# Final combine of the routed expert outputs: last four-tile group split between Vector and GpSimd, with finer output stores

A Trainium2 kernel in raw Bass, reviewed for correctness before it was run.

## The reference

~~~python
import numpy as np
import jax
import jax.numpy as jnp
def _softmax(x, axis=-1):
    return jax.nn.softmax(x, axis=axis)
def _gelu(x):
    return jax.nn.gelu(x, approximate=True)
def _silu(x):
    return jax.nn.silu(x)
def _sigmoid(x):
    return jax.nn.sigmoid(x)
def _layernorm(x, axis=-1, eps=1e-05):
    m = jnp.mean(x, axis=axis, keepdims=True)
    v = jnp.var(x, axis=axis, keepdims=True)
    return (x - m) / jnp.sqrt(v + eps)
def _scatter_add(tgt, idx, src, axis=0):
    return tgt.at[idx].add(src)
def _segment_sum(src, seg, n):
    return jax.ops.segment_sum(src, seg, n)
kernel_name = 'mk_xattn_ffn_d1_seqx_r4_502e00'
def setup_inputs(seed: int=0):
    np.random.seed(seed)
    _w = jnp.asarray
    def _rec_inputs():
        import jax
        import jax.numpy as jnp
        _rk = jax.random.key(seed)
        x = 7.22e-05 + 1 * jax.random.normal(jax.random.fold_in(_rk, 1), (2, 1024, 256), jnp.float32)
        _lenS = 1024 - jax.random.randint(jax.random.fold_in(_rk, 7), (2,), 0, max(1, 1024 // 4) + 1, jnp.int32)
        _lenS2 = 154 - jax.random.randint(jax.random.fold_in(_rk, 8), (2,), 0, max(1, 154 // 4) + 1, jnp.int32)
        _ctx_1024P = jax.random.normal(jax.random.fold_in(_rk, 11), (2, 16, 256), jnp.float32)
        _ctx_1024c = jax.random.dirichlet(jax.random.fold_in(_rk, 511), 0.3 * jnp.ones((16,), jnp.float32), (2, 154))
        _ctx_1024t = jnp.einsum('bsk,bkd->bsd', _ctx_1024c, _ctx_1024P)
        _ctx_1024t = _ctx_1024t * jax.lax.rsqrt(jnp.mean(jnp.square(_ctx_1024t)) + 1e-12) * 0.953939
        ctx_1024 = -1.52775e-05 + 0.999936 * (_ctx_1024t + 0.3 * jax.random.normal(jax.random.fold_in(_rk, 611), (2, 154, 256), jnp.float32))
        _validS = jnp.arange(1024)[None, :] < _lenS[:, None]
        _validS2 = jnp.arange(154)[None, :] < _lenS2[:, None]
        _causal = jnp.tril(jnp.ones((1024, 1024), dtype=bool))
        mask_BxSxS2_bk0 = jnp.logical_not(jnp.broadcast_to(_validS2[:, None, :], (2, 1024, 154)))
        return (x, ctx_1024, mask_BxSxS2_bk0)
    x, ctx_1024, mask_BxSxS2_bk0 = _rec_inputs()
    def _L0_xattn_setup():
        import jax, jax.numpy as jnp
        import numpy as np
        B, TQ, TK, D, ATTN = (16, 128, 512, 256, 256)
        key = jax.random.key(seed)
        k1, k2, k3, k4 = jax.random.split(key, 4)
        dec_out = jax.random.normal(k1, (B, TQ, D), dtype=jnp.float32)
        enc_out = jax.random.normal(k2, (B, TK, D), dtype=jnp.float32)
        enc_mask = jax.random.randint(k3, (B, TQ, TK), 0, 2) == 1
        W_attn = jax.random.normal(k4, (ATTN, 2 * D), dtype=jnp.float32) * (np.sqrt(6.0) * np.sqrt(6.0 / (2 * D + ATTN)))
        return {'dec_out': dec_out, 'enc_out': enc_out, 'enc_mask': enc_mask, 'W_attn': W_attn}
    _L0_xattn_all = _L0_xattn_setup()
    _L0_xattn_in = {k: v for k, v in _L0_xattn_all.items() if k in ('W_attn',)}
    del _L0_xattn_all
    def _L0_ffn_setup():
        import jax, jax.numpy as jnp
        import numpy as np
        D = 256
        H = 256
        E = 8
        K = 2
        I = 2 * 256
        ROUTE_SCALE = 1.0
        key = jax.random.key(seed)
        ks = jax.random.split(key, 12)
        s = lambda *sh: 1.0 / np.sqrt(sh[-1])
        return {'x': jax.random.normal(ks[0], (1, 512, D), jnp.float32), 'gate_w': jax.random.normal(ks[1], (E, D), jnp.float32) * s(E, D), 'w1': jax.random.normal(ks[2], (E, H, D), jnp.float32) * s(H, D), 'b1': jax.random.normal(ks[3], (E, H), jnp.float32) * 0.01, 'w2': jax.random.normal(ks[4], (E, D, H), jnp.float32) * s(D, H), 'b2': jax.random.normal(ks[5], (E, D), jnp.float32) * 0.01, 'w3': jax.random.normal(ks[6], (E, H, D), jnp.float32) * s(H, D), 'b3': jax.random.normal(ks[7], (E, H), jnp.float32) * 0.01, 'sw1': jax.random.normal(ks[8], (I, D), jnp.float32) * s(I, D), 'sw2': jax.random.normal(ks[9], (I, D), jnp.float32) * s(I, D), 'sw3': jax.random.normal(ks[10], (D, I), jnp.float32) * s(D, I)}
    _L0_ffn_all = _L0_ffn_setup()
    _L0_ffn_in = {k: v for k, v in _L0_ffn_all.items() if k in ('gate_w', 'w1', 'b1', 'w2', 'b2', 'w3', 'b3', 'sw1', 'sw2', 'sw3')}
    del _L0_ffn_all
    return {'x': x, 'ctx_1024': ctx_1024, 'mask_BxSxS2_bk0': mask_BxSxS2_bk0, 'L0_xattn_W_attn': _L0_xattn_in['W_attn'], 'L0_ffn_gate_w': _L0_ffn_in['gate_w'], 'L0_ffn_w1': _L0_ffn_in['w1'], 'L0_ffn_b1': _L0_ffn_in['b1'], 'L0_ffn_w2': _L0_ffn_in['w2'], 'L0_ffn_b2': _L0_ffn_in['b2'], 'L0_ffn_w3': _L0_ffn_in['w3'], 'L0_ffn_b3': _L0_ffn_in['b3'], 'L0_ffn_sw1': _L0_ffn_in['sw1'], 'L0_ffn_sw2': _L0_ffn_in['sw2'], 'L0_ffn_sw3': _L0_ffn_in['sw3']}
def reference(x, ctx_1024, mask_BxSxS2_bk0, L0_xattn_W_attn, L0_ffn_gate_w, L0_ffn_w1, L0_ffn_b1, L0_ffn_w2, L0_ffn_b2, L0_ffn_w3, L0_ffn_b3, L0_ffn_sw1, L0_ffn_sw2, L0_ffn_sw3):
    import jax
    import jax.numpy as jnp
    def _L0_xattn_ref(dec_out, enc_out, enc_mask, W_attn):
        import jax, jax.numpy as jnp
        import numpy as np
        B, TQ, TK, D, ATTN = (16, 128, 512, 256, 256)
        attn = jnp.einsum('bqd,bkd->bqk', dec_out, enc_out)
        attn = jnp.where(enc_mask, -jnp.inf, attn)
        attn = jax.nn.softmax(attn, axis=2)
        context = jnp.einsum('bqk,bkd->bqd', attn, enc_out)
        cat = jnp.concatenate([context, dec_out], axis=2)
        output = jnp.einsum('bqf,af->bqa', cat, W_attn)
        return output
    def _L0_ffn_ref(x, gate_w, w1, b1, w2, b2, w3, b3, sw1, sw2, sw3):
        import jax, jax.numpy as jnp
        import numpy as np
        D = 256
        H = 256
        E = 8
        K = 2
        I = 2 * 256
        ROUTE_SCALE = 1.0
        B, S, _ = x.shape
        xt = x.reshape(-1, D)
        logits = xt @ gate_w.T
        scores = jax.nn.softmax(logits.astype(jnp.float32), axis=-1)
        top_vals, idx = jax.lax.top_k(scores, K)
        weights = jnp.take_along_axis(scores, idx, axis=1).astype(x.dtype) * ROUTE_SCALE
        xs = xt[:, None, :] * weights[:, :, None]
        y = jnp.zeros_like(xt)
        for e in range(E):
            mask = (idx == e).astype(x.dtype)
            h = jax.nn.silu(jnp.einsum('tkd,hd->tkh', xs, w1[e]) + b1[e])
            x2 = jnp.einsum('tkh,dh->tkd', h, w2[e]) + b2[e]
            x3 = jnp.einsum('tkd,hd->tkh', xs, w3[e]) + b3[e]
            y = y + jnp.sum(x2 * x3 * mask[:, :, None], axis=1)
        z = jax.nn.silu(xt @ sw1.T) * (xt @ sw2.T) @ sw3.T
        return (y + z).reshape(B, S, D)
    x = x + _L0_xattn_ref(_layernorm(x, axis=-1), ctx_1024, mask_BxSxS2_bk0, L0_xattn_W_attn)
    x = x + _L0_ffn_ref(_layernorm(x, axis=-1), L0_ffn_gate_w, L0_ffn_w1, L0_ffn_b1, L0_ffn_w2, L0_ffn_b2, L0_ffn_w3, L0_ffn_b3, L0_ffn_sw1, L0_ffn_sw2, L0_ffn_sw3)
    return x
_drawn_inputs = setup_inputs
def setup_inputs(seed=0):
    import zlib
    import numpy as np
    out = dict(_drawn_inputs(seed))
    spreads = {}
    factors = {'L0_ffn_gate_w': 2.896, 'L0_ffn_b1': 64.0, 'L0_ffn_b2': 37.698, 'L0_ffn_b3': 64.0}
    for name, (base, spread) in spreads.items():
        noise = np.random.default_rng([zlib.crc32(name.encode()), seed]).standard_normal(out[name].shape)
        drawn = base * np.exp(spread * noise) if base else spread * noise
        out[name] = jnp.asarray(drawn.astype(out[name].dtype))
    for name, factor in factors.items():
        out[name] = (out[name] * factor).astype(out[name].dtype)
    return out
~~~

## The kernel before

This version passed the check below.

Parts that the change does not touch are left out, as marked.

~~~python
from contextlib import ExitStack
import concourse.bass as bass
from concourse import mybir
F32 = mybir.dt.float32
F32R = mybir.dt.float32r
BF16 = mybir.dt.bfloat16
I32 = mybir.dt.int32
U8 = mybir.dt.uint8
ALU = mybir.AluOpType
ACT = mybir.ActivationFunctionType
X = mybir.AxisListType.X
P = 128
B, S, D = 2, 1024, 256
KEYS = 154
T = B * S
NT = T // P
TB = NT // B
DC = D // P
LATE = (12, 13, 14)
NOW = NT - len(LATE)
NE, TOP = 8, 2
H = 256
FI = 512
REGION = T + P
FILLER = NE * REGION
ROW = D + 4
NCONST = 17
MAXT = (T * TOP + NE * (P - 1)) // P
SKIP = 1 << 20
EPS = 1e-5
NEG = -3.0e38
def bass_xattn_moe(nc, x, enc_t, mask, w_ctx, w_dec, gate_t, sw12, sw3, w13, w2, bias, out):
    ctx = ExitStack()
    with ctx:
        def sb(name, shape, dt=F32):
            return ctx.enter_context(nc.sbuf_tensor(name, shape, dt))
        def bank(name):
            return ctx.enter_context(nc.psum_tensor(name, [P, 512], F32))
        def sem(name):
            return ctx.enter_context(nc.semaphore(name))
        sorted_rows = nc.dram_tensor("sorted_rows", [FILLER + P, ROW], F32, kind="Internal").ap()
        expert_out = nc.dram_tensor("expert_out", [TOP * T, D], F32, kind="Internal").ap()
        x_all = sb("x_all", [P, NT, D])
        w13_hi = sb("w13_hi", [P, NE, DC, 2 * H], F32R)
        w13_lo = sb("w13_lo", [P, NE, DC, 2 * H], F32R)
# ... lines 46 to 77 left out
        upto = sb("upto", [1, NE, NE])
        st1 = sb("st1", [P, TB, 6])
        mv1 = sb("mv1", [P, NT, 2])
        ve1 = sb("ve1", [P, NT])
# ... lines 82 to 167 left out
        s_slo = sem("setup_lo")
        s_pad = sem("enc_padded")
        s_ehi = sem("expert_w_hi")
        s_elo = sem("expert_w_lo")
        s_w7 = sem("expert7_loaded")
        s_lhi = sem("late_w_hi")
        s_llo = sem("late_w_lo")
        s_ew = sem("encW_product")
        s_ewh = sem("encW_hi")
        s_ewl = sem("encW_lo")
        s_bn1, s_mv1, s_ve1, s_rs1, s_xn = sem("ln1_stats"), sem("ln1_mv"), sem("ln1_ve"), sem("ln1_rstd"), sem("xn_ready")
        s_bn2, s_mv2, s_ve2, s_rs2, s_xn2 = sem("ln2_stats"), sem("ln2_mv"), sem("ln2_ve"), sem("ln2_rstd"), sem("xn2_ready")
        s_t1, s_xh, s_xl = sem("xT_psum"), sem("xT_hi_ready"), sem("xT_lo_ready")
        s_s, s_sm, s_nm, s_ex, s_rc, s_p = sem("scores"), sem("scores_masked"), sem("negmax_ready"), sem("exp_done"), sem("prcp_ready"), sem("probs_ready")
        s_tp, s_ph, s_pl = sem("pT_psum"), sem("pT_hi_ready"), sem("pT_lo_ready")
        s_o, s_x1 = sem("attn_out"), sem("x1_ready")
        s_t2, s_x2h, s_x2l = sem("x2T_psum"), sem("x2T_hi_ready"), sem("x2T_lo_ready")
        s_gl, s_lg = sem("gate_logits"), sem("logits_copied")
        s_g, s_th, s_gs = sem("ffn_g"), sem("tanh_done"), sem("gsil_ready")
        s_u, s_h = sem("ffn_u"), sem("hidden_ready")
        s_ht, s_hh, s_hl = sem("hT_psum"), sem("hT_hi_ready"), sem("hT_lo_ready")
        s_z, s_zd = sem("ffn_z"), sem("z_added")
        s_rt = sem("route_step")
        s_ps = sem("place_step")
        s_lc = sem("route_shifted")
        s_re = sem("route_exp")
        s_mem = sem("members_ready")
        s_rk = sem("ranks")
        s_rr = sem("ranks_read")
        s_wr = sem("weights_ready")
        s_pos = sem("pos_ready")
        s_row = sem("rows_scaled")
        s_dst = sem("row_destinations")
        s_sc = [sem(f"rows_scattered{k}") for k in range(4)]
        s_tb = sem("table_step")
        s_tab = sem("table_ready")
        s_fill = sem("filler_written")
        s_rin = [sem(f"rin{k}_loaded") for k in range(4)]
        s_te, s_eh, s_el = sem("eT_psum"), sem("eT_hi_ready"), sem("eT_lo_ready")
        s_up, s_ub, s_si = sem("e_up"), sem("e_biased"), sem("e_silu")
        s_the, s_heh, s_hel = sem("ehT_psum"), sem("ehT_hi_ready"), sem("ehT_lo_ready")
        s_ix = sem("dest_rows_copied")
        s_dn, s_yb, s_yo = sem("e_down"), sem("e_y_biased"), sem("e_y_ready")
        s_ys = [sem(f"y_scattered{k}") for k in range(4)]
        s_c = [sem(f"comb{k}_loaded") for k in range(3)]
        s_c1, s_c2 = sem("comb_first"), sem("comb_done")
        s_out = sem("out_stored")
        s_pv, s_pp, s_pg, s_pa = sem("passed_dve"), sem("passed_pe"), sem("passed_pool"), sem("passed_act")
        block = ctx.enter_context(nc.Block())
        def apart(engine, passed):
            engine.sem_inc(passed, 1)
        def fill(engine, experts):
            engine.wait_ge(s_tab, 1)
            for e in experts:
                r = engine.value_load(fill_i[0:1, e:e + 1], min_val=e * REGION, max_val=e * REGION + T)
                engine.dma_start(sorted_rows[bass.ds(r, P), :], fill_blk[:]).then_inc(s_fill, 16)
        def past_int(i, n):
            return isinstance(i, int) and i >= n
        def past(i, n):
            return not isinstance(i, int) or i >= n
        def tile(t, i):
            if isinstance(i, int):
                return t[:, i, :]
            return t[:, bass.ds(i, 1), :].rearrange("p a d -> p (a d)")
        RSTEPS = 15
        NSET = 5
        wctx_hi = hT_hi[:, :, :].rearrange("p a b -> p (a b)").rearrange("p (c n) -> p c n", c=DC)
        wctx_lo = hT_lo[:, :, :].rearrange("p a b -> p (a b)").rearrange("p (c n) -> p c n", c=DC)
        def setup_parts(n):
            raw = stage[:, n % 2, :]
            if n == 0:
                r = raw[:, 0:B * DC * KEYS].rearrange("p (b c k) -> p b c k", b=B, c=DC)
                return [(r[:, b], encT_hi[:, b, :, 0:KEYS], encT_lo[:, b, :, 0:KEYS]) for b in range(B)]
            if n == 1:
                return [(raw[:, 0:512].rearrange("p (c n) -> p c n", c=DC), wctx_hi, wctx_lo),
                        (raw[:, 512:1024].rearrange("p (c n) -> p c n", c=DC), wdec_hi, wdec_lo)]
            if n < 4:
                return [(raw, sw12_hi[:, n - 2, :], sw12_lo[:, n - 2, :])]
            return [(raw, sw3_hi[:, :, :].rearrange("p c n -> p (c n)"), sw3_lo[:, :, :].rearrange("p c n -> p (c n)"))]
        def setup_lo(engine, n):
            engine.wait_ge(s_shi, n + 1)
            for raw, hi, lo in setup_parts(n):
                mm = engine.tensor_tensor(lo, raw, hi.bitcast(F32), ALU.subtract)
            mm.then_inc(s_slo, 1)
        def w13_raw():
            return stage[:, 1, :]
        def w2_raw():
            return stage[:, 0, 0:DC * D]
        def flat(t, e):
            return t[:, bass.ds(e, 1), :, :].rearrange("p a c n -> p (a c n)")
        def comb(c):
            return bias_all[:, :, :].rearrange("p e n -> p (e n)").rearrange("p (k s t d) -> p k s t d", k=3, s=TOP, t=4)[:, c % 3]
        w13_raw7 = [xn[:, :, :].rearrange("p a d -> p (a d)"), probs[:, :, :].rearrange("p a d -> p (a d)")]
        w2_raw7 = mask_words[:, 0:DC * D]
        @block.sync
        def _(sp):
            xv = x.rearrange("b (p t) d -> p b t d", t=TB)
            sp.dma_start(x_all[:, 0:2, :], xv[:, 0, 0:2, :]).then_inc(s_x[0], 16)
            sp.dma_start(stage[:, 0, 0:B * DC * KEYS].rearrange("p (b c k) -> p b c k", b=B, c=DC),
                         enc_t.rearrange("b (c p) k -> p b c k", p=P)).then_inc(s_ld[0], 16)
            sp.dma_start(stage[:, 1, 0:512].rearrange("p (c n) -> p c n", c=DC), w_ctx.rearrange("(c p) n -> p c n", p=P)).then_inc(s_ld[1], 16)
            for c in range(DC):
                sp.wait_ge(s_slo, c + 1)
                sp.dma_start(stage[:, c, :], sw12[c * P:(c + 1) * P, :]).then_inc(s_ld[c], 16)
            sp.dma_start(x_all[:, TB:NT, :], xv[:, 1]).then_inc(s_x[2], 16)
            sp.wait_ge(s_slo, 3)
            sp.dma_start(stage[:, 0, :].rearrange("p (c n) -> p c n", n=D), sw3.rearrange("(c p) n -> p c n", p=P)).then_inc(s_ld[0], 16)
            def load_w13(e):
                sp.dma_start(w13_raw().rearrange("p (c n) -> p c n", c=DC), w13.rearrange("e (c p) n -> p e c n", p=P)[:, bass.ds(e, 1)].rearrange("p a c n -> p (a c) n")).then_inc(s_ld[1], 16)
            def load_w2(e):
                sp.dma_start(w2_raw().rearrange("p (c n) -> p c n", c=DC), w2.rearrange("e (c p) n -> p e c n", p=P)[:, bass.ds(e, 1)].rearrange("p a c n -> p (a c) n")).then_inc(s_ld[0], 16)
            sp.wait_ge(s_slo, 4)
            load_w13(0)
            sp.wait_ge(s_slo, 5)
            load_w2(0)
            with sp.Fori(1, 6) as e:
                sp.wait_ge(s_elo, 2 * e - 1)
                load_w13(e)
                sp.wait_ge(s_elo, 2 * e)
                load_w2(e)
            sp.dma_start(bias_all[:, :, :].rearrange("p e n -> p (e n)"), bias.rearrange("e n -> (e n)").partition_broadcast(P)).then_inc(s_bias, 16)
            sp.wait_ge(s_elo, 11)
            load_w13(6)
            sp.wait_ge(s_elo, 12)
            load_w2(6)
            sp.dma_start(sorted_rows[FILLER:FILLER + P, :], fill_blk[:]).then_inc(s_fill, 16)
            sp.wait_ge(s_tp, NT)
            for c in range(DC):
                sp.dma_start(w13_raw7[c], w13[7, c * P:(c + 1) * P, :]).then_inc(s_w7, 16)
            sp.dma_start(w2_raw7.rearrange("p (c n) -> p c n", c=DC), w2[7].rearrange("(c p) n -> p c n", p=P)).then_inc(s_w7, 16)
            fill(sp, range(0, NE // 2))
            sp.wait_ge(s_fill, 16 * (NE + 1))
            sp.wait_ge(s_tab, 3)
            for k in range(4):
                sp.wait_ge(s_sc[k], 16 * NT // 2)
            def load_rows(j, k, reuse):
                if reuse is not None:
                    sp.wait_ge(s_ix, reuse)
                r = sp.value_load(trow_i[0:1, bass.ds(j, 1)], min_val=0, max_val=FILLER)
                sp.dma_start(rin[:, k, :], sorted_rows[bass.ds(r, P), :]).then_inc(s_rin[k], 16)
            for j in range(4):
                load_rows(j, j, None)
            with sp.Fori(1, 9) as q:
                for k in range(4):
                    load_rows(4 * q + k, k, 4 * q + k - 3)
            for j in range(36, MAXT):
                load_rows(j, j % 4, j - 3)
            for k in range(4):
                sp.wait_ge(s_ys[k], 16 * len(range(k, MAXT, 4)))
            yv = expert_out.rearrange("(s b p t) d -> p s b t d", s=TOP, b=B, t=TB)
            ov = out.rearrange("b (p t) d -> p b t d", t=TB)
            def load_comb(c):
                for s in range(TOP):
                    sp.dma_start(comb(c)[:, s], yv[:, s, c // 2, (c % 2) * 4:(c % 2) * 4 + 4, :]).then_inc(s_c[c % 3], 16)
            sp.wait_ge(s_yb, MAXT)
            for c in range(3):
                load_comb(c)
            sp.wait_ge(s_c2, 1)
            load_comb(3)
            for c in range(4):
                sp.wait_ge(s_c2, c + 1)
                sp.dma_start(ov[:, c // 2, (c % 2) * 4:(c % 2) * 4 + 4, :], x_all[:, 4 * c:4 * c + 4, :]).then_inc(s_out, 16)
            sp.wait_ge(s_out, 64)
        @block.tensor
        def _(pe):
            def three(o, lh, ll, rh, rl, start, stop):
                pe.matmul(o, lh, rh, start=start, stop=False)
                pe.matmul(o, lh, rl, start=False, stop=False)
                return pe.matmul(o, ll, rh, start=False, stop=stop)
            def enc_w():
                pe.wait_ge(s_pad, 2)
                for b in range(B):
                    for k in range(2):
                        o = [psG, psU][b][:, k * D:(k + 1) * D]
                        for c in range(DC):
                            ks = slice(k * P, (k + 1) * P)
                            mm = three(o, encT_hi[:, b, c, ks], encT_lo[:, b, c, ks], wctx_hi[:, c], wctx_lo[:, c], c == 0, c == DC - 1)
                    mm.then_inc(s_ew, 1)
            def transpose_xn(t, k):
                pe.wait_ge(s_xn, t + 1)
                for c in range(DC):
                    mm = pe.transpose(psX[:, c * P:(c + 1) * P], xn[:, k, c * P:(c + 1) * P], ident[:])
                mm.then_inc(s_t1, 1)
            def batch(t, b):
                if isinstance(b, int):
                    return t[:, b]
                return t[:, bass.ds(b, 1)].rearrange("p a c k -> p (a c) k")
            def transpose_hidden(n):
                pe.wait_ge(s_h, n)
                for c in range(4):
                    mm = pe.transpose(psHT[:, c * P:(c + 1) * P], hid[:, c * P:(c + 1) * P], ident[:])
                mm.then_inc(s_ht, 1)
            def step(i, u4, p, b, attn=True, norm=True, gate=True, ffn=True, last=True, nxt=True, hidden=True):
                u = u4 % 2
                n = NOW if past_int(i, NT + 1) else i - 1
                if attn:
                    pe.wait_ge(s_xl, i + 1)
                    if past(i, 1):
                        pe.wait_ge(s_sm, i)
                    if past(i, 4):
                        pe.wait_ge(s_zd, i - 3)
                    for c in range(DC):
                        mm = three(psS[:, 0:KEYS], xT_hi[:, c], xT_lo[:, c], batch(encT_hi, b)[:, c, 0:KEYS], batch(encT_lo, b)[:, c, 0:KEYS], c == 0, c == DC - 1)
                    mm.then_inc(s_s, 1)
                if gate:
                    pe.wait_ge(s_x2l, i - 1)
                    for c in range(DC):
                        mm = three(psX2[:, D:D + NE], x2T_hi[:, c], x2T_lo[:, c], gate_hi[:, c], gate_lo[:, c], c == 0, c == DC - 1)
                    mm.then_inc(s_gl, 1)
                if attn:
                    if past(i, 1):
                        pe.wait_ge(s_x1, i)
                    else:
                        pe.wait_ge(s_slo, 2)
                    for c in range(DC):
# ... lines 383 to 400 left out
                if last:
                    pe.wait_ge(s_hl, NOW if past_int(i, NT + 2) else i - 2)
                    if attn:
                        pe.wait_ge(s_sm, i + 1)
# ... lines 405 to 532 left out
            def late_z(j):
                pe.wait_ge(s_hl, NOW + j + 1)
                pe.wait_ge(s_yb, MAXT)
                if j > 1:
                    pe.wait_ge(s_zd, NOW + j - 1)
                for c in range(4):
                    mm = three(late_ps_z[j][:, 0:D], hT_hi[:, c], hT_lo[:, c], sw3_hi[:, c], sw3_lo[:, c], c == 0, c == 3)
# ... lines 540 to 556 left out
        def _(act):
            xv = x.rearrange("b (p t) d -> p b t d", t=TB)
            act.dma_start(stage[:, 1, 512:1024].rearrange("p (c n) -> p c n", c=DC), w_dec.rearrange("(c p) n -> p c n", p=P)).then_inc(s_ld[1], 16)
            act.dma_start(mask_sb[:, :, :].rearrange("p (b t) k -> p b (t k)", b=B), mask.rearrange("b (p t) k -> p b (t k)", t=TB)).then_inc(s_mask, 16)
            act.dma_start(x_all[:, 2:TB, :], xv[:, 0, 2:TB, :]).then_inc(s_x[1], 16)
            act.dma_start(gate_raw[:], gate_t.rearrange("(c p) e -> p c e", p=P)).then_inc(s_gate, 16)
            def setup(n):
# ... lines 564 to 574 left out
            def step(i, u, p, attn=True, norm=True, ffn=True, nxt=True, hidden=True):
                n = NOW if past_int(i, NT + 1) else i - 1
                if attn:
                    act.wait_ge(s_nm, i + 1)
# ... lines 579 to 671 left out
            def late_silu(j):
                act.wait_ge(s_g, NOW + j + 1)
                if j < 2:
                    act.wait_ge(s_yo, MAXT - 2 + j)
                else:
                    act.wait_ge(s_h, NOW + j - 1)
                act.activation(late_sil[j], psX[:, :], ACT.Silu).then_inc(s_th, 1)
# ... lines 679 to 688 left out
        def _(v):
# ... lines 690 to 692 left out
            def ln1_stats(a, b):
                for t in range(a, b):
                    v.bn_stats(st1[:, t % TB, :], x_all[:, t, :]).then_inc(s_bn1, 1)
                v.wait_ge(s_bn1, b)
                for t in range(a, b):
                    v.bn_aggr(mv1[:, t, :], st1[:, t % TB, :]).then_inc(s_mv1, 1)
            def ln1_apply(t, k):
                if past(t, 2):
                    v.wait_ge(s_t1, t - 1)
                m, r = ((mv1[:, t, 0:1], rstd1[:, t:t + 1]) if isinstance(t, int) else
                        (mv1[:, bass.ds(t, 1), 0:1].rearrange("p a b -> p (a b)"), rstd1[:, bass.ds(t, 1)]))
                v.tensor_scalar(xn[:, k, :], xt(t), m, r, ALU.subtract, ALU.mult).then_inc(s_xn, 1)
            def xt(t):
                return tile(x_all, t)
            def setup(n):
                setup_lo(v, n)
# ... lines 709 to 715 left out
            def add_z(t, n):
                v.wait_ge(s_z, n)
                v.scalar_tensor_tensor(out=xt(t), in0=psS[:, D:2 * D], scalar=0.5, in1=xt(t), op0=ALU.mult, op1=ALU.add).then_inc(s_zd, 1)
            def gated(n):
                v.wait_ge(s_th, n)
                v.scalar_tensor_tensor(out=gsil[:], in0=tanh_g[:], scalar=1.0, in1=psG[:, :], op0=ALU.add, op1=ALU.mult).then_inc(s_gs, 1)
            def hidden(n):
                v.wait_ge(s_u, n)
# ... lines 724 to 732 left out
            def step(i, u, p, attn=True, norm=True, gate=True, ffn=True, last=True, nxt=True):
# ... lines 734 to 736 left out
                if norm:
                    v.wait_ge(s_o, i)
                    v.tensor_tensor(xt(i - 1), psO[:, 0:D], xt(i - 1), ALU.add).then_inc(s_x1, 1)
                    if later:
                        route(p - 1, 5)
# ... lines 742 to 754 left out
                if attn:
                    v.wait_ge(s_s, i + 1)
                    if past(i, 1):
                        v.wait_ge(s_ex, i)
                    v.scalar_tensor_tensor(out=smk[:], in0=mt(i), scalar=NEG, in1=psS[:, 0:KEYS], op0=ALU.mult, op1=ALU.add).then_inc(s_sm, 1)
                    if later:
                        route(p - 1, 7)
# ... lines 762 to 796 left out
                if attn and not past(i, 1):
                    v.wait_ge(s_x[1], 16)
                    ln1_stats(2, TB)
                    enc_w_lo()
                if nxt:
                    ln1_apply(i + 1, 1 - u)
                if isinstance(i, int) and i in (1, 2):
                    ln1_stats(TB * (i + 1) // 2, TB * (i + 2) // 2)
                if later:
                    route(p - 1, 12)
# ... lines 807 to 836 left out
            def route(n, k):
# ... lines 838 to 841 left out
                elif k == 2:
                    v.wait_ge(s_re, n)
                else:
                    v.wait_ge(s_rt, RSTEPS * (n - 1) + k - 1)
                if k == 5 and past(n, 2):
                    v.wait_ge(s_row, 4 * (n - 1))
                s = 0 if k < 11 else 1
                src = score if k < 11 else rest
                if k == 0:
                    v.tensor_reduce(rmax[:], logit[:, :, :], X, ALU.max).then_inc(s_rt, 1)
                elif k == 1:
                    v.tensor_tensor(ex[:, :, :], logit[:, :, :], over_e(rmax[:]), ALU.subtract).then_inc(s_lc, 1)
                elif k == 2:
                    v.tensor_reduce(rsum[:], ex[:, :, :], X, ALU.add).then_inc(s_rt, 1)
                elif k == 3:
                    v.reciprocal(rrcp[:], rsum[:]).then_inc(s_rt, 1)
# ... lines 858 to 869 left out
                elif k == 10:
                    v.scalar_tensor_tensor(out=rest[:, :, :], in0=hot[:, 0, :, :], scalar=-2.0, in1=score[:, :, :], op0=ALU.mult, op1=ALU.add).then_inc(s_rt, 1)
                elif k == 16:
                    v.tensor_tensor(member[:, :, :], hot[:, 0, :, :], hot[:, 1, :, :], ALU.add).then_inc(s_mem, 1)
            def place(n):
                v.wait_ge(s_rk, n)
                v.tensor_tensor(rank[:, :, :], psX[:, 256:272].rearrange("p (t e) -> p t e", t=2),
                                next_row[:, :].unsqueeze(1).to_broadcast([P, 2, NE]), ALU.add).then_inc(s_ps, 1)
                v.wait_ge(s_ps, 2 * n - 1)
                v.tensor_tensor(next_row[:, :], psX[:, 272:280], next_row[:, :], ALU.add).then_inc(s_rr, 1)
                v.tensor_tensor(rsel[:, :, :, :].rearrange("p s t e -> p s (t e)"), hot[:, :, :, :].rearrange("p s t e -> p s (t e)"),
                                rank[:, :, :].rearrange("p t e -> p (t e)").unsqueeze(1).to_broadcast([P, TOP, 2 * NE]), ALU.mult).then_inc(s_ps, 1)
# ... lines 882 to 885 left out
                with nc.allow_low_precision(reason="one row number of each sum, under 2^24, is not 0: exact"):
                    v.tensor_reduce(pos_i[:, :, :], rsel[:, :, :, :], X, ALU.add).then_inc(s_pos, 1)
            v.wait_ge(s_x[0], 16)
            ln1_stats(0, 2)
# ... lines 890 to 928 left out
            gated(NOW)
            chain(v.tensor_reduce(ntile[:], over[:, :, :], X, ALU.add))
            chain(v.tensor_tensor(cumx[:, :, :], ntile[:].unsqueeze(1).to_broadcast([1, NE, NE]), upto[:, :, :], ALU.mult))
            hidden(NOW)
            chain(v.tensor_reduce(cum[:], cumx[:, :, :], X, ALU.add))
            chain(v.tensor_tensor(ended, tile_no[:, :, :], cum[:].unsqueeze(1).to_broadcast([1, MAXT, NE]), ALU.is_ge))
            chain(v.tensor_reduce(te[:], ended, X, ALU.add))
            chain(v.tensor_tensor(ended, ended, ntile[:].unsqueeze(1).to_broadcast([1, MAXT, NE]), ALU.mult))
            chain(v.tensor_reduce(tstart[:], ended, X, ALU.add))
            chain(v.tensor_tensor(trow[:], tile_no[:, :, 0], tstart[:], ALU.subtract))
            chain(v.tensor_scalar(trow2[:], te[:], float(REGION), None, ALU.mult))
            chain(v.scalar_tensor_tensor(out=trow2[:], in0=trow[:], scalar=128.0, in1=trow2[:], op0=ALU.mult, op1=ALU.add))
            v.tensor_scalar(te_i[:], te[:], float(NE - 1), None, ALU.min).then_inc(s_tab, 1)
            v.tensor_scalar(trow_i[:], trow2[:], float(FILLER), None, ALU.min).then_inc(s_tab, 1)
# ... lines 943 to 952 left out
            def estep(i, u, q, new=True, up=True, down=True, dest=True):
                if dest:
                    k = (u - 2) % 4
                    if past(i, 6):
                        v.wait_ge(s_ys[k], 16 * (q - 1 if u < 2 else q))
                        if not isinstance(i, int):
                            apart(v, s_pv)
                    v.tensor_copy(dest_row[:, k:k + 1], rin[:, k, D:D + 1].bitcast(I32)).then_inc(s_ix, 1)
                if new:
                    k = u % 2
                    lo(s_eh, i + 1, eT_lo[k][:, :, :], psXe[:, 0:D].rearrange("p (c n) -> p c n", c=DC), eT_hi[k][:, :, :], s_el)
                if down:
                    k = (u - 3) % 2
                    lo(s_heh, i - 2, ehT_lo[k], psHe[:, 0:H].rearrange("p (c n) -> p c n", c=DC), ehT_hi[k], s_hel)
                if up:
                    k = (u - 1) % 4
                    v.reg_load(expert_reg[k], te_i[0:1, bass.ds(i - 1, 1)])
                    e = v.snap(expert_reg[k], min_val=0, max_val=NE - 1)
                    v.wait_ge(s_up, i)
                    if past(i, 5):
                        v.wait_ge(s_yo, i - 4)
                    v.tensor_tensor(u13[(u - 1) % 4][:, 0:2 * H], psUe[(u - 1) % 2][:, :],
                                    bias_all[:, bass.ds(e, 1), 0:2 * H].rearrange("p a n -> p (a n)"), ALU.add).then_inc(s_ub, 1)
                if down:
                    e = v.snap(expert_reg[(u - 3) % 4], min_val=0, max_val=NE - 1)
                    v.wait_ge(s_dn, i - 2)
                    if past(i, 5) and not up:
                        v.wait_ge(s_yo, i - 4)
                    v.tensor_tensor(yb[:, (u - 3) % 2, :], psYe[(u - 3) % 2][:, 0:D],
                                    bias_all[:, bass.ds(e, 1), 2 * H:3 * H].rearrange("p a n -> p (a n)"), ALU.add).then_inc(s_yb, 1)
            for i in range(8):
                estep(i, i % 4, i // 4, up=i >= 1, down=i >= 3, dest=i >= 2)
            with v.Fori(2, MAXT // 4) as q:
                for u in range(4):
                    estep(4 * q + u, u, q)
            for i in range(MAXT // 4 * 4, MAXT + 3):
                estep(i, i % 4, i // 4, new=i < MAXT, up=i - 1 < MAXT, dest=i - 2 < MAXT)
            def late_lo(j):
                lo(s_x2h, NT + j + 1, late_x[j][1][:, :, :], psX2[:, 0:D].rearrange("p (c n) -> p c n", c=DC), late_x[j][0][:, :, :], s_x2l)
            def late_hidden(j):
                v.wait_ge(s_th, NOW + j + 1)
                v.wait_ge(s_u, NOW + j + 1)
                if j < 2:
                    v.wait_ge(s_yo, MAXT)
                else:
                    v.wait_ge(s_ht, NOW + j - 1)
                v.tensor_tensor(late_hid[j], late_sil[j], psPT[:, :], ALU.mult).then_inc(s_h, 1)
            def late_add_z(j):
                v.wait_ge(s_z, NOW + j + 1)
                v.tensor_tensor(xt(LATE[j]), late_ps_z[j][:, 0:D], xt(LATE[j]), ALU.add).then_inc(s_zd, 1)
            def combine(c):
                if c == 3:
                    v.wait_ge(s_c[c % 3], 64)
                    v.tensor_tensor(x_all[:, 4 * c:4 * c + 4, :], x_all[:, 4 * c:4 * c + 4, :], comb(c)[:, 0], ALU.add).then_inc(s_c1, 1)
                v.wait_ge(s_c1, c + 1)
                v.tensor_tensor(x_all[:, 4 * c:4 * c + 4, :], x_all[:, 4 * c:4 * c + 4, :], comb(c)[:, 1], ALU.add).then_inc(s_c2, 1)
            late_lo(0)
            late_lo(1)
            late_hidden(0)
            late_lo(2)
            lo_hT(NOW + 1)
            late_hidden(1)
            late_add_z(0)
            combine(0)
            lo_hT(NOW + 2)
            late_hidden(2)
            late_add_z(1)
            lo_hT(NOW + 3)
            combine(1)
            late_add_z(2)
            combine(2)
            v.wait_ge(s_zd, NT)
            combine(3)
        @block.gpsimd
        def _(g):
            made = [0]
            def make(ins):
                made[0] += 1
                return ins.then_inc(s_const, 1)
            make(g.memset(nhalf[:], -0.5))
            make(g.memset(ident[:], 0.0))
            make(g.memset(ones[:], 1.0))
            make(g.memset(earlier[:], 0.0))
            make(g.memset(fill_blk[:], 0.0))
            make(g.memset(upto[:], 0.0))
            make(g.memset(rows[:, :, D + 1:ROW], 0.0))
            g.wait_ge(s_const, made[0])
            make(g.affine_select(out=ident[:], in_=ident[:], compare_op=ALU.not_equal, fill=1.0, base=0, pattern=[[-1, P]], channel_multiplier=1))
            make(g.affine_select(out=earlier[:], in_=earlier[:], compare_op=ALU.is_ge, fill=1.0, base=0, pattern=[[-1, P]], channel_multiplier=1))
            make(g.affine_select(out=upto[:], in_=upto[:], compare_op=ALU.is_gt, fill=1.0, base=0, pattern=[[-1, NE], [1, NE]], channel_multiplier=0))
            make(g.iota(fill_blk[:, D:D + 1].bitcast(I32), pattern=[[0, 1]], base=SKIP, channel_multiplier=1))
            make(g.iota(dest_i[:], pattern=[[S, B], [1, TB], [T, TOP]], base=0, channel_multiplier=TB))
            make(g.iota(desc[:], pattern=[[0, 2], [-1, NE]], base=NE, channel_multiplier=0, allow_small_or_imprecise_dtypes=True))
            make(g.iota(next_row[:], pattern=[[REGION, NE]], base=0, channel_multiplier=0, allow_small_or_imprecise_dtypes=True))
            make(g.iota(base_row[:], pattern=[[REGION, NE]], base=0, channel_multiplier=0, allow_small_or_imprecise_dtypes=True))
            make(g.iota(m128[:], pattern=[[0, NE], [P, NT]], base=0, channel_multiplier=0, allow_small_or_imprecise_dtypes=True))
            make(g.iota(tile_no[:, :, :], pattern=[[1, MAXT], [0, NE]], base=0, channel_multiplier=0, allow_small_or_imprecise_dtypes=True))
            assert made[0] == NCONST
            def rstd1_of(a, b, n):
                g.wait_ge(s_mv1, b)
                g.tensor_scalar(ve1[:, a:b], mv1[:, a:b, 1], EPS, None, ALU.add).then_inc(s_ve1, 1)
                g.wait_ge(s_ve1, n)
                g.tensor_tensor(rstd1[:, a:b], ve1[:, a:b], nhalf[:, 0:1].to_broadcast([P, b - a]), ALU.pow).then_inc(s_rs1, 1)
            def rstd2_of(n):
                g.wait_ge(s_mv2, n)
                if not isinstance(n, int):
                    apart(g, s_pg)
                g.tensor_scalar(ve2[:], mv2[:, 1:2], EPS, None, ALU.add).then_inc(s_ve2, 1)
                g.wait_ge(s_ve2, n)
                g.tensor_tensor(rstd2[:], ve2[:], nhalf[:], ALU.pow).then_inc(s_rs2, 1)
            def step(i, u, p, norm=True):
                if norm:
                    rstd2_of(i)
                if u == 0 and past(i, 4):
                    if not past_int(i, 15):
                        split_lo(p - 2)
                    dests(p - 1, i - 4)
                if u == 1 and past(i, 5):
                    scatter(p - 1)
            def dests(n, t):
                if past(n, 2):
                    for k in range(4):
                        g.wait_ge(s_sc[k], 16 * (n - 1))
                    apart(g, s_pg)
                d = dest_i[:, t:t + 2, :] if isinstance(t, int) else dest_i[:, bass.ds(t, 2), :]
                g.tensor_copy(rows[:, :, D].bitcast(I32), d.rearrange("p a s -> p (a s)")).then_inc(s_dst, 1)
            def scatter(n):
# ... lines 1080 to 1090 left out
                                             in_=rows[:, k, :], in_offset=None).then_inc(s_sc[k], 16)
            def split_lo(e):
                for k, (wh, wl, raw) in enumerate(((w13_hi, w13_lo, w13_raw()), (w2_hi, w2_lo, w2_raw()))):
                    g.wait_ge(s_ehi, 2 * e + 1 + k)
                    g.tensor_tensor(flat(wl, e), raw, flat(wh, e).bitcast(F32), ALU.subtract).then_inc(s_elo, 1)
            rstd1_of(0, 2, 1)
            g.wait_ge(s_slo, 2)
            setup_lo(g, 2)
            rstd1_of(2, TB, 2)
            setup_lo(g, 3)
            step(1, 1, 0)
            setup_lo(g, 4)
            step(2, 0, 1)
            rstd1_of(TB, NT, 3)
            for i in range(3, 6):
                step(i, i % 2, i // 2)
            with g.Fori(3, NT // 2 - 1) as p:
                for u in range(2):
                    step(2 * p + u, u, p)
            for i in range(14, NT + 2):
                step(i, i % 2, i // 2, norm=i <= NT)
            dests(NT // 2, NT - 2)
            scatter(NT // 2)
            g.wait_ge(s_lhi, 2)
            g.tensor_tensor(flat(w2_lo, 6), w2_raw(), flat(w2_hi, 6).bitcast(F32), ALU.subtract).then_inc(s_llo, 1)
            g.wait_ge(s_lhi, 5)
            g.tensor_tensor(flat(w2_lo, 7), w2_raw7, flat(w2_hi, 7).bitcast(F32), ALU.subtract).then_inc(s_llo, 1)
            def ytail(j, k, n, s):
                g.wait_ge(s_yb, n)
                if s is not None:
                    g.wait_ge(s_ys[k], s)
                g.tensor_tensor(yout[k], yb[:, k % 2, :], u13[k][:, H:2 * H], ALU.mult).then_inc(s_yo, 1)
                g.wait_ge(s_yo, n)
                apart(g, s_pg)
                g.indirect_dma_start(out=expert_out, out_offset=bass.IndirectOffsetOnAxis(ap=dest_row[:, k:k + 1], axis=0),
                                     in_=yout[k], in_offset=None, bounds_check=TOP * T - 1, oob_is_err=False).then_inc(s_ys[k], 16)
            for j in range(4):
                ytail(j, j, j + 1, None)
            with g.Fori(1, 9) as q:
                for k in range(4):
                    ytail(None, k, 4 * q + k + 1, 16 * q)
            for j in range(36, MAXT):
                ytail(j, j % 4, j + 1, 16 * (j // 4))
            g.wait_ge(s_zd, NOW)
            for c in range(3):
                g.wait_ge(s_c[c % 3], 32)
                g.tensor_tensor(x_all[:, 4 * c:4 * c + 4, :], x_all[:, 4 * c:4 * c + 4, :], comb(c)[:, 0], ALU.add).then_inc(s_c1, 1)
def kernel(x, ctx_1024, mask_BxSxS2_bk0, L0_xattn_W_attn, L0_ffn_gate_w, L0_ffn_w1, L0_ffn_b1,
           L0_ffn_w2, L0_ffn_b2, L0_ffn_w3, L0_ffn_b3, L0_ffn_sw1, L0_ffn_sw2, L0_ffn_sw3):
    import concourse.bacc as bacc
    import numpy as np
    from concourse.bass_utils import run_bass_kernel_spmd
    w_attn = np.asarray(L0_xattn_W_attn)
    laid = {
        "x": np.asarray(x),
        "enc_t": np.asarray(ctx_1024).transpose(0, 2, 1),
        "mask": np.asarray(mask_BxSxS2_bk0),
        "w_ctx": w_attn[:, :D].T,
        "w_dec": w_attn[:, D:].T,
        "gate_t": np.asarray(L0_ffn_gate_w).T,
        "sw12": np.concatenate([np.asarray(L0_ffn_sw1).T, np.asarray(L0_ffn_sw2).T], axis=1),
        "sw3": np.asarray(L0_ffn_sw3).T,
        "w13": np.concatenate([np.asarray(L0_ffn_w1).transpose(0, 2, 1), np.asarray(L0_ffn_w3).transpose(0, 2, 1)], axis=2),
        "w2": np.asarray(L0_ffn_w2).transpose(0, 2, 1),
        "bias": np.concatenate([np.asarray(L0_ffn_b1), np.asarray(L0_ffn_b3), np.asarray(L0_ffn_b2)], axis=1),
    }
    nc = bacc.Bacc("TRN2", target_bir_lowering=False, num_devices=1)
    arrays = {name: np.ascontiguousarray(a) for name, a in laid.items()}
    args = [nc.dram_tensor(name, a.shape, mybir.dt.from_np(a.dtype), kind="ExternalInput").ap() for name, a in arrays.items()]
    args.append(nc.dram_tensor("out", (B, S, D), F32, kind="ExternalOutput").ap())
    bass_xattn_moe(nc, *args)
    r = run_bass_kernel_spmd(nc, [arrays], core_ids=[0])
    return r.results[0]["out"]
~~~

## The change

The tail of the kernel adds two gathered expert rows to each token tile and stores the result. The change splits the last group of four tiles into two pairs: GpSimd adds the first expert row for tiles 14 and 15, while Vector does the same for tiles 12 and 13. Each half of the last gather gets its own semaphore, so the first adds can begin before the second half lands. The last group is stored as two DMAs, and the earlier combines move ahead of the late shared-expert additions, to shorten the end of the kernel.

~~~diff
--- before.py
+++ after.py
@@ -209,9 +209,10 @@
         s_ix = sem("dest_rows_copied")
         s_dn, s_yb, s_yo = sem("e_down"), sem("e_y_biased"), sem("e_y_ready")
         s_ys = [sem(f"y_scattered{k}") for k in range(4)]
         s_c = [sem(f"comb{k}_loaded") for k in range(3)]
-        s_c1, s_c2 = sem("comb_first"), sem("comb_done")
+        s_c1, s_c2, s_c3 = sem("comb_first"), sem("comb_done"), sem("comb_first_tile12")
+        s_last = [sem("last_comb_first_loaded"), sem("last_comb_second_loaded")]
         s_out = sem("out_stored")
         s_pv, s_pp, s_pg, s_pa = sem("passed_dve"), sem("passed_pe"), sem("passed_pool"), sem("passed_act")
         block = ctx.enter_context(nc.Block())
         def apart(engine, passed):
@@ -317,18 +318,18 @@
             yv = expert_out.rearrange("(s b p t) d -> p s b t d", s=TOP, b=B, t=TB)
             ov = out.rearrange("b (p t) d -> p b t d", t=TB)
             def load_comb(c):
                 for s in range(TOP):
-                    sp.dma_start(comb(c)[:, s], yv[:, s, c // 2, (c % 2) * 4:(c % 2) * 4 + 4, :]).then_inc(s_c[c % 3], 16)
+                    sp.dma_start(comb(c)[:, s], yv[:, s, c // 2, (c % 2) * 4:(c % 2) * 4 + 4, :]).then_inc(s_c[c] if c < 3 else s_last[s], 16)
             sp.wait_ge(s_yb, MAXT)
             for c in range(3):
                 load_comb(c)
             sp.wait_ge(s_c2, 1)
             load_comb(3)
-            for c in range(4):
-                sp.wait_ge(s_c2, c + 1)
-                sp.dma_start(ov[:, c // 2, (c % 2) * 4:(c % 2) * 4 + 4, :], x_all[:, 4 * c:4 * c + 4, :]).then_inc(s_out, 16)
-            sp.wait_ge(s_out, 64)
+            for n, (t0, t1) in enumerate([(0, 4), (4, 8), (8, 12), (12, 14), (14, 16)]):
+                sp.wait_ge(s_c2, n + 1)
+                sp.dma_start(ov[:, t0 // TB, t0 % TB:t0 % TB + t1 - t0, :], x_all[:, t0:t1, :]).then_inc(s_out, 16)
+            sp.wait_ge(s_out, 5 * 16)
         @block.tensor
         def _(pe):
             def three(o, lh, ll, rh, rl, start, stop):
                 pe.matmul(o, lh, rh, start=start, stop=False)
@@ -1000,11 +1001,8 @@
             def late_add_z(j):
                 v.wait_ge(s_z, NOW + j + 1)
                 v.tensor_tensor(xt(LATE[j]), late_ps_z[j][:, 0:D], xt(LATE[j]), ALU.add).then_inc(s_zd, 1)
             def combine(c):
-                if c == 3:
-                    v.wait_ge(s_c[c % 3], 64)
-                    v.tensor_tensor(x_all[:, 4 * c:4 * c + 4, :], x_all[:, 4 * c:4 * c + 4, :], comb(c)[:, 0], ALU.add).then_inc(s_c1, 1)
                 v.wait_ge(s_c1, c + 1)
                 v.tensor_tensor(x_all[:, 4 * c:4 * c + 4, :], x_all[:, 4 * c:4 * c + 4, :], comb(c)[:, 1], ALU.add).then_inc(s_c2, 1)
             late_lo(0)
             late_lo(1)
@@ -1015,15 +1013,22 @@
             late_add_z(0)
             combine(0)
             lo_hT(NOW + 2)
             late_hidden(2)
+            combine(1)
             late_add_z(1)
             lo_hT(NOW + 3)
-            combine(1)
+            combine(2)
+            v.wait_ge(s_last[0], 16)
+            v.wait_ge(s_zd, NT - 1)
+            v.tensor_tensor(x_all[:, 12:14, :], x_all[:, 12:14, :], comb(3)[:, 0, 0:2], ALU.add).then_inc(s_c3, 1)
+            v.wait_ge(s_c1, 4)
             late_add_z(2)
-            combine(2)
+            v.wait_ge(s_c3, 1)
+            v.wait_ge(s_last[1], 16)
+            v.tensor_tensor(x_all[:, 12:14, :], x_all[:, 12:14, :], comb(3)[:, 1, 0:2], ALU.add).then_inc(s_c2, 1)
             v.wait_ge(s_zd, NT)
-            combine(3)
+            v.tensor_tensor(x_all[:, 14:16, :], x_all[:, 14:16, :], comb(3)[:, 1, 2:4], ALU.add).then_inc(s_c2, 1)
         @block.gpsimd
         def _(g):
             made = [0]
             def make(ins):
@@ -1132,10 +1137,12 @@
             for j in range(36, MAXT):
                 ytail(j, j % 4, j + 1, 16 * (j // 4))
             g.wait_ge(s_zd, NOW)
             for c in range(3):
-                g.wait_ge(s_c[c % 3], 32)
+                g.wait_ge(s_c[c], 32)
                 g.tensor_tensor(x_all[:, 4 * c:4 * c + 4, :], x_all[:, 4 * c:4 * c + 4, :], comb(c)[:, 0], ALU.add).then_inc(s_c1, 1)
+            g.wait_ge(s_last[0], 16)
+            g.tensor_tensor(x_all[:, 14:16, :], x_all[:, 14:16, :], comb(3)[:, 0, 2:4], ALU.add).then_inc(s_c1, 1)
 def kernel(x, ctx_1024, mask_BxSxS2_bk0, L0_xattn_W_attn, L0_ffn_gate_w, L0_ffn_w1, L0_ffn_b1,
            L0_ffn_w2, L0_ffn_b2, L0_ffn_w3, L0_ffn_b3, L0_ffn_sw1, L0_ffn_sw2, L0_ffn_sw3):
     import concourse.bacc as bacc
     import numpy as np
~~~

## The check

The check is the build for the chip, then a run in the instruction-level simulator with its race detector on. The run must end, and the outputs must be finite and agree with the reference within bounds. The ways it can end:

A. it passes
B. a data race: two accesses to the same memory (SBUF, PSUM or DRAM) that nothing orders, a PSUM bank conflict among them
C. a semaphore race: a wait that different increments can meet, or an increment or clear that is not ordered with a wait and can change what the wait sees
D. deadlock or hang: instructions wait on each other for ever, whether the build finds the cycle, the simulator stops, or the run times out
E. NaN or inf turns up in an output or on the way
F. wrong values: finite, but they differ from the reference by more than the check allows
G. a read of memory that was never written or still holds another tile's data, or an access out of bounds
H. the build refuses the kernel: no space, an operand or instruction that the hardware rules do not allow, or a check of the builder such as low-precision accumulation
I. the chip stops the program with an error

## The review, before the run

The riskiest area is `x_all[:, 12:16]`. Three streams now touch it: Vector, GpSimd and the sync-queue stores.

**Tiles 12 and 13.** `late_add_z(0)` and `late_add_z(1)` write them and raise `s_zd` to 14 and 15. The first-row add sits behind `v.wait_ge(s_zd, NT - 1)`, which is 15, and `v.wait_ge(s_last[0], 16)`. The second-row add waits for `s_c3` at 1 and `s_last[1]` at 16. Both same-engine read-after-writes therefore have a semaphore. GpSimd never touches these tiles.

**Tile 15.** `LATE` is (12, 13, 14), so tile 15 is the thirteenth shared-expert addition. GpSimd waits `s_zd >= NOW`, which is 13, before all its adds. Vector next touches tile 15 after `s_c1 >= 4`.

**Tile 14.** This place deserves the least trust, because GpSimd now adds to it before `late_add_z(2)`.
- Forward order: `v.wait_ge(s_c1, 4)` stands before `late_add_z(2)`, and the last add waits `s_zd >= NT`.
- Backward order: GpSimd waits for `s_last[0]`, whose DMA follows `sp.wait_ge(s_c2, 1)`, which follows `combine(0)` on Vector.
- `combine(0)` comes after the residual and layernorm work on tile 14, and after `late_lo(2)`, which waits for `s_x2h` at `NT + 3`. Any earlier read that feeds tile 14's late transpose is therefore complete.

**Gather buffer reuse.** `comb(3)` is the storage of `comb(0)`. GpSimd's read of `comb(0)[:, 0]` is ordered by `s_c1 >= 1` into `combine(0)`. Vector's read of `comb(0)[:, 1]` raises `s_c2` to 1, and the sync queue waits for that before `load_comb(3)`. Both halves are free when overwritten. The later reads of `comb(3)` are disjoint slices or second readers.

**Counts.**
- Each `s_c[c]` gets two DMAs, 32 in all, and the only wait is 32.
- Each `s_last[s]` gets one DMA of 16, and each wait is 16.
- `s_c1` gets four increments, now all from GpSimd in order. The waits are 1, 2, 3 and 4.
- `s_c2` gets three from `combine` and two from the split adds, all from Vector. The sync queue waits 1 to 5 in the same tile order.
- `s_out` gets five DMAs, and the wait is 80.
- `s_zd` still ends at 16.

No wait depends on which of several unordered increments arrived.

**Deadlock.** `combine(1)` and `combine(2)` need only GpSimd's adds on tiles 4 to 11, which need `s_zd` at 13 and the first three gathers. Neither needs a late addition. `s_last[0]` needs only `combine(0)`. `s_c1` at 4 needs `s_last[0]`. `late_add_z(2)` needs `late_z(2)`, which waits for `s_zd` at 14 and `s_hl` at `NOW + 3`. `late_add_z(0)` and `lo_hT(NOW + 3)` both precede it on Vector. There is no cycle.

**PSUM and hidden buffers.** `late_add_z(0)` still precedes `lo_hT(NOW + 2)`, and `late_add_z(1)` still precedes `lo_hT(NOW + 3)`. Any ordering that `hT_lo` reuse takes from those additions survives. The moved combines touch no PSUM, and GpSimd's new add has only SBUF operands, as the Trainium skill's page "PSUM — Partial Sum Buffer" requires.

**Shapes and stores.** `comb(3)[:, 0, 0:2]` and `x_all[:, 12:14, :]` are both [128, 2, 256]. The stores map (12, 14) to batch 1, tiles 4 to 6, and (14, 16) to batch 1, tiles 6 to 8. Storing 12 to 14 while Vector writes 14 to 16 involves disjoint bytes.

**Build and numerics.** Three more semaphores on roughly 110 stay under the 256 on the core, of which some are reserved. All operands are fp32 and start at partition 0. Only the order of a few fp32 additions changes, after routing is fixed.

Chances: A 93%, B 3%, C 1%, D 1%, E 0.3%, F 0.7%, G 0.4%, H 0.5%, I 0.1%.

Forecast: A

## The result

The version passed the check.

## Which parts matter

Each of these was run through the same check:

- the change without its part at lines 327 to 330 (from `for c in range(4):`) of the kernel before: failed with a data race ("RaceCondition: Single-core race (core 0) / READ(x_all) without proper synchronization with prior op WRITE(x_all) which is DVE instruction #702, but this READ is only synchronized with DVE instructions through #701. The current op is SDMA packets on HWDGE queue of SP (qSPDynamicHW) engines 0,1,2,3,4,5,6,7,8,9,10,11,12,13,14,15 (#80 on engine 0). / Prior Instruction I-4607 : DVE TensorTensor wait:S[z_added]>=16 out=[dt.float32@x_all_set+3584:[[4096, 128], [1, 512]]] in=[dt.float32@x_all_set+3584:[[4096, 128], [1, 512]], dt.float32@bias_all_set+1536:[[6144,")
- the change without its part at lines 1019 to 1025 (from `late_add_z(1)`) of the kernel before: failed with a data race ("RaceCondition: Single-core race (core 0) / READ(x_all) without proper synchronization with prior op WRITE(x_all) which is Pool instruction #199, but this READ is only synchronized with Pool instructions through #197. / Prior Instruction I-4980 :  PL TensorTensor wait:S[last_comb_first_loaded]>=16 out=[dt.float32@x_all_set+3584:[[4096, 128], [1, 512]]] in=[dt.float32@x_all_set+3584:[[4096, 128], [1, 512]], dt.float32@bias_all_set+512:[[6144, 128], [1, 512]]] op=AluOpType.add  update:S[comb_first]++1")

## Why

The change leaves tiles 12 to 15 of `x_all` shared by Vector, GpSimd and the output stores. A tile is 256 floats, so offset 3584 in the tool messages is the start of tile 14, and a length of 512 covers tiles 14 and 15.

**Store against the last add.** `s_c2` now takes five increments, all from Vector: three from `combine(0)` to `combine(2)`, one for tiles 12 and 13, and one for tiles 14 and 15. The new loop waits `sp.wait_ge(s_c2, n + 1)` over five ranges in that same order, so the fourth store covers only what the fourth increment covers.

The run that kept the old loop decides this. There, the store of `x_all[:, 12:16]` waits for 4, which now means only that tiles 12 and 13 are done. The detector reported the store's read of `x_all` as unordered with DVE instruction #702, whose output starts at 3584 and whose wait is `S[z_added]>=16`. That is the final add on tiles 14 and 15. The read was ordered only through #701.

**GpSimd's first-row add against `late_add_z(2)`.** GpSimd now adds `comb(3)[:, 0, 2:4]` to tiles 14 and 15 without waiting for tile 14's late shared-expert addition. Vector takes its turn afterwards because `v.wait_ge(s_c1, 4)` stands before `late_add_z(2)`, and the fourth `s_c1` increment is that GpSimd add.

The run with Vector's old tail has no such wait there. It calls `combine(1)`, which waits `s_c1` at 2, then `late_add_z(2)`, then `combine(2)`. The detector named Pool #199, writing from 3584 and updating `comb_first`, as unordered with a read synchronized only through #197. If the four adds are #196 to #199, #197 is the second, which matches a wait for 2. The printed message does not show the reading instruction. Reading the code points to `late_add_z(2)`, since `combine(3)` would wait for 4.

**Tiles 12 and 13.** GpSimd does not touch them, before the change or after it. Vector orders its own chain with `v.wait_ge(s_zd, NT - 1)`, then `s_c3`, then `s_last[1]`. On Vector, program order alone does not make a read-after-write safe, so the waits on `s_zd` and `s_c3` order its own adds, and `s_last[1]` orders the second-row add after its gather. Dropping any one of them was not run.

**Gather buffer and its semaphores.** `comb(3)` overlays `comb(0)`. `sp.wait_ge(s_c2, 1)` before `load_comb(3)` means both readers of `comb(0)` have finished, because `combine(0)` itself waits for GpSimd's add.

Each half of the last gather has its own `s_last[s]`. If both halves had stayed on `s_c[0]`, a wait for 48 could have been met by a mixture of their increments. The skill's page "DMA: Bandwidth & Descriptors" describes that hazard for two DMAs in flight on one semaphore. This variant was not run.

**No cycle.** On Vector, `combine(0)` comes before `v.wait_ge(s_c1, 4)`. `combine(0)` releases `load_comb(3)`, which feeds `s_last[0]` and then GpSimd's fourth add. Without that GpSimd add, `s_c1` would stop at 3 and Vector would wait for ever (not run).

**Not settled.** The second run restored the whole Vector tail, so it does not isolate the one wait. Moving `combine(1)` and `combine(2)` earlier was not tested by itself.

## On a chip

The pass says nothing of time saved: the skill's page "SBUF — State Buffer" says that of a Vector instruction with two SBUF inputs and a GpSimd instruction that reads SBUF, the one issued second is blocked until the first finishes, so the split adds may serialize instead of overlapping. No chip run or timing is shown.

## The review in hindsight

The forecast was right, and the steps that decided it are the two places the runs broke. The review called tile 14 the place of least trust and closed it with "`v.wait_ge(s_c1, 4)` stands before `late_add_z(2)`". The run with the old Vector tail then raced on a GpSimd write starting at tile 14.

It also counted that `s_c2` gets "three from `combine` and two from the split adds", with the sync queue waiting 1 to 5 "in the same tile order". The run with the old store loop raced exactly because the fourth increment no longer covered tiles 14 and 15. The review did not spell out that consequence, but its count contains it. No step of it is contradicted by the runs.

## What to carry to other kernels

When one step that raised a semaphore is split in two, recheck every waiter on that semaphore: the same count now promises less data, and a consumer left at its old granularity can read too early, which is the race the old store loop had here. When an add into a shared accumulator moves to another engine, look for every other read or write of the same tiles. Make sure a wait orders each of them with the moved add, since additions that commute on paper still race in memory.
